# A change to a kernel

A Trainium2 kernel in raw Bass. Each change is traced through the code before it is run; then its result is given, and at the end why.

## The inputs

The reference program's inputs, by name, type and shape:

~~~text
L0_attn_x: float32 [2, 2048, 256]
L0_attn_query_proj: float32 [16, 16, 256]
L0_attn_key_proj: float32 [16, 16, 256]
L0_attn_value_proj: float32 [16, 64, 256]
L0_attn_output_proj: float32 [256, 16, 64]
L0_ffn_w_gate: float32 [704, 256]
L0_ffn_w_up: float32 [704, 256]
L0_ffn_w_down: float32 [256, 704]
L0_c: float32 [2, 256]
L0_wmod: float32 [256, 1536]
~~~

## The kernel

This version passes the check below. Parts that the changes do not touch are left out, as marked.

~~~python
import concourse.bass as bass
from concourse import mybir
from contextlib import ExitStack
F32 = mybir.dt.float32
F16 = mybir.dt.float16
BF16 = mybir.dt.bfloat16
I32 = mybir.dt.int32
F32R = mybir.dt.float32r
ALU = mybir.AluOpType
ACT = mybir.ActivationFunctionType
AX = mybir.AxisListType
B, N, D, H, VD, F = 2, 2048, 256, 16, 64, 704
HV = H * VD
P = 128
NT = N // P
EPS = 1e-5
BELOW_ONE = 1.0 - 2.0 ** -24
SNAP = 1.5 * 2.0 ** 22
# ... lines 19 to 22 left out
GROUP = 4
NG = NT // GROUP
JT = H * NT
JG = JT // GROUP
# ... lines 27 to 30 left out
FCH = 6
TILES = B * NT
QUADS = TILES // GROUP
V_AT, E_AT = 98272, 163808
WV_AT, WO_AT, OST_AT, VP_AT, WGU_AT, WQ_AT, WK_AT = 90080, 81888, 73696, 67552, 56288, 54240, 52192
HI_AT, ST_AT = 48096, 35808
class Tally:
    def __init__(self, sem, step=1):
        self.sem, self.step = sem, step
    def past(self, k):
        return self.sem, self.step * (k + 1)
class Own:
    def __init__(self, sem):
        self.sem, self.n = sem, 0
    def next(self):
        self.n += 1
        return self.sem, self.n
def bank_uses():
    tables, lasts = [], []
# ... lines 50 to 56 stand in the diff
        order += [(("v", 2 * b * NT + n), 2 + n % 2) for n in range(2 * EARLY, 2 * NT)]
        table, last = {}, [None] * 4
        for use, q in order:
# ... lines 60 to 64 left out
def adaln_block(nc, x, cT, wmod, wq, wk, wv, wo, wgu, wd, out):
    ctx = ExitStack()
    with ctx:
        def sb(name, shape, dt=F32):
            return ctx.enter_context(nc.sbuf_tensor(name, shape, dt))
        def place(name, shape, at, dt=F32):
            return nc.alloc_sbuf_tensor_at(name, shape, dt, offset=at)
        def tally(name, step=1):
            return Tally(ctx.enter_context(nc.semaphore(name)), step)
        def own(name):
            return Own(ctx.enter_context(nc.semaphore(name)))
        pe, act, dve, pool, sp = nc.tensor, nc.scalar, nc.vector, nc.gpsimd, nc.sync
# ... lines 77 to 83 stand in the diff
        stk = place("stk", [P, 2, N], ST_AT + 4096, F16)
        wq_hi = place("wq_hi", [P, 2, 256], HI_AT, F32R)
        wk_hi = place("wk_hi", [P, 2, 256], HI_AT + 2048, F32R)
# ... lines 87 to 90 left out
        wguT = place("wguT", [P, 2, 2 * F], WGU_AT)
        wdT = sb("wdT", [P, FCH, D])
        ga = sb("ga", [P, B, D])
        gb = sb("gb", [P, B, D])
# ... lines 95 to 101 left out
        ident = sb("ident", [P, P])
# ... lines 103 to 113 stand in the diff
        fac = sb("fac", [P, 4, GROUP, 2])
        st6 = sb("st6", [P, NG, GROUP, 6])
        mv = sb("mv", [P, NG, GROUP, 2])
        ve = sb("ve", [P, NG, GROUP])
        rstd = sb("rstd", [P, NG, GROUP])
# ... lines 119 to 127 stand in the diff
        undo = sb("undo", [P, 5])
        undo_gu = sb("undo_gu", [P, B])
        wide_max = sb("wide_max", [P, 4, B])
        h_top = sb("h_top", [P, 4])
        h_lift = sb("h_lift", [P, 4])
        h_size = sb("h_size", [P, 4])
        h_undo = sb("h_undo", [P, 4])
# ... lines 135 to 138 left out
        slot = [ctx.enter_context(nc.psum_tensor(f"slot{i}", [P, 1024], F32)) for i in range(3)]
        acc = ctx.enter_context(nc.psum_tensor("acc", [P, 1024], F32))
        quarter = [slot[2][:, 0:512], slot[2][:, 512:1024], acc[:, 0:512], acc[:, 512:1024]]
        def region(tensor, at, *shape):
            size = 1
            for s in shape:
                size *= s
            v = tensor[:, at:at + size]
            if len(shape) == 2:
                return v.rearrange("p (a b) -> p a b", b=shape[1])
            if len(shape) == 3:
                return v.rearrange("p (a b c) -> p a b c", b=shape[1], c=shape[2])
            return v
        def blocks(ap):
            return ap.rearrange("p (a b) -> p a b", b=16)
        def wide(ap, nb):
            return ap.unsqueeze(2).to_broadcast([P, nb, 16])
        wgu_r = region(v_sb, 13568, 11, D)
        wd_r = [region(v_sb, 10752, F), region(v_sb, 10752 + F, F)]
# ... lines 158 to 165 stand in the diff
        hT_lo = [place(f"hT_lo{g}", [P, 2, 512], E_AT + at * 4, F32R) for g, at in enumerate(hT_at)]
        hT_hi = [place(f"hT_hi{g}", [P, 2, 512], E_AT + (at + 1024) * 4, F32R) for g, at in enumerate(hT_at)]
        wq_lo = place("wq_lo", [P, 2, 256], WQ_AT, F32R)
# ... lines 169 to 179 left out
        o_r = place("o_r", [P, 2, 2, 8, 256], V_AT, F32R)
        upper = place("upper", [P, 8, HV], V_AT + 8192 * 4, F32R)
        xi_r = [v_v[:, 8:12, 512 + s * D:512 + (s + 1) * D] for s in range(2)]
# ... lines 183 to 193 stand in the diff
        mix_sq = e_sb[:, 3712:4192].bitcast(BF16)
        mix_q = region(e_sb, 4192, 2, F + D)
        zx = region(e_sb, 6112, D)
        sg = region(e_sb, 7136, 2, F)
        outb = region(e_sb, 10080, 3, D)
        xqT_lo = place("xqT_lo", [P, 2, 2 * P], E_AT + 6368 * 4, F16)
        xqT_hi = place("xqT_hi", [P, 2, 2 * P], WQ_AT, F16)
        hqT_lo = place("hqT_lo", [P, 2, FCH * P], E_AT + 8544 * 4, F16)
        hqT_hi = place("hqT_hi", [P, 2, FCH * P], E_AT + 8544 * 4 + 3072, F16)
# ... lines 203 to 205 left out
        def down_at(i):
            return acc[:, 512:512 + D] if i + 1 < TILES else acc[:, 0:D]
        def mix_range(i):
# ... lines 209 to 215 stand in the diff
        o_out = tally("o_out", 64)
        o_in = [tally(f"o_in{s}", 32) for s in range(2)]
        x_in = [tally(f"x_in{s}", 16) for s in range(2)]
        out_out = [tally(f"out_out{s}", 16) for s in range(3)]
# ... lines 220 to 240 stand in the diff
        dve_own = own("dve_own")
        mod_mm, rows_mm, tok_turned, qk_mm = tally("mod_mm"), tally("rows_mm"), tally("tok_turned"), tally("qk_mm")
        v_mm, gu_turn, dn_turn, scored = tally("v_mm"), tally("gu_turn"), tally("dn_turn"), tally("scored")
        half_attended = tally("half_attended")
        attended, bound_mm, proj_mm, x_turned = tally("attended"), tally("bound_mm"), tally("proj_mm"), tally("x_turned")
        gate_mm, up_mm, h_turned, down_mm = tally("gate_mm"), tally("up_mm"), tally("h_turned"), tally("down_mm")
        rstd2_made = tally("rstd2_made")
        top_made, tops_out, got_tops = tally("top_made"), tally("tops_out", 16), tally("got_tops", 16)
        tops_read, levels_made = tally("tops_read"), tally("levels_made")
# ... lines 250 to 266 left out
        def quarter_of(b, kind, n):
            return quarter[uses[b][kind, n][0]]
# ... lines 269 to 308 left out
        def sync_program():
# ... lines 310 to 317 left out
            for b in range(B):
# ... lines 319 to 332 left out
                for p in range(2):
                    for r in range(4):
                        sp.wait_ge(*part_out[p][r].past(b * NG // 2 + 1))
# ... lines 336 to 355 stand in the diff
                    if j == JT - 8 and b + 1 < B:
                        sp.wait_ge(*vp_made.past(b * JG + JG - 4))
                        for g in range(NG):
                            load_x(b + 1, g)
                    if j in (JT - 8, JT - 4) and b == B - 1:
                        q = (j - JT + 8) // 4
                        sp.wait_ge(*vp_made.past(b * JG + JG - 4 + q))
                        load_heads(q)
                    if j == JT and b == B - 1:
                        sp.wait_ge(*vp_made.past(b * JG + JG - 2))
# ... lines 366 to 370 left out
                        load_stack(b, j // NT + 2)
# ... lines 372 to 378 stand in the diff
                if i % 2 == 1 and i // 2 + 2 < TILES // 2:
# ... lines 380 to 382 left out
            for s in range(3):
                sp.wait_ge(*out_out[s].past((TILES - 1 - s) // 3))
        def products(o, pairs):
            for n, (xl, xh, wl, wh) in enumerate(pairs):
                for m, (a, w) in enumerate(((xh, wh), (xh, wl), (xl, wh))):
                    mm = pe.matmul(o, a, w, start=(n == 0 and m == 0), stop=(n == len(pairs) - 1 and m == 2))
            return mm
# ... lines 390 to 408 left out
        def take_quarter(b, kind, n):
            q, before = uses[b][kind, n]
            if before:
                pe.wait_ge(*quarter_read(before))
            elif b == 0 and q < 2:
                pe.wait_ge(*mod_cols.past(0))
            elif b and q < 2:
                pe.wait_ge(*exped.past(b * UNITS - 1))
            elif b:
                pe.wait_ge(*(took_low if q == 2 else took_high).past(b * H - 1))
            return quarter[q]
# ... lines 420 to 429 left out
        def queries_keys(b, g, r):
# ... lines 431 to 433 left out
            products(o, [(w_lo[:, k, rows * P:(rows + 1) * P], w_hi[:, k, rows * P:(rows + 1) * P],
                          hT_lo[g][:, k, :], hT_hi[g][:, k, :]) for k in range(2)]).then_inc(qk_mm.sem)
        def values(b, i, c):
            g, m = divmod(i, GROUP)
            o = take_quarter(b, "v", 2 * (b * NT + i) + c)
            products(o, [(hT_lo[g][:, k, m * P:(m + 1) * P], hT_hi[g][:, k, m * P:(m + 1) * P],
                          wv_lo[:, k, c * 512:(c + 1) * 512], wv_hi[:, k, c * 512:(c + 1) * 512])
# ... lines 441 to 452 stand in the diff
                k, lo = n // 3, n % 3 * 4
                o = take_quarter(0, "gu", n)
                for j in range(min(4, 11 - lo)):
                    mm = pe.transpose(o[:, j * P:(j + 1) * P], wgu_r[:, lo + j, k * P:(k + 1) * P], ident[:, :])
                mm.then_inc(gu_turn.sem)
# ... lines 458 to 555 left out
        def turn_x(i):
# ... lines 557 to 561 left out
            for k in range(2):
                mm = pe.transpose(acc[:, 768 + k * P:768 + (k + 1) * P],
                                  mix_q[:, (i + 1) % 2, F + k * P:F + (k + 1) * P], ident[:, :])
            mm.then_inc(x_turned.sem)
        def down(i):
# ... lines 567 to 578 stand in the diff
            if i:
                pe.wait_ge(*hq_low.past(i - 1))
            else:
                pe.wait_ge(*x2_made.past(2))
            for c in range(FCH):
                mm = pe.transpose(tp[:, c * P:(c + 1) * P], mix_q[:, (i + 3) % 2, c * P:(c + 1) * P], ident[:, :])
            mm.then_inc(h_turned.sem)
        def gate_up(i):
            pe.wait_ge(*xq_low.past(i))
            if i:
# ... lines 589 to 595 stand in the diff
                    n0 = w * F + c * 352
                    mm = products(gu[w][:, c * 512:c * 512 + 352],
                                  [(xqT_lo[:, i % 2, k * P:(k + 1) * P], xqT_hi[:, i % 2, k * P:(k + 1) * P],
                                    wgu_lo[k][:, n0:n0 + 352], wgu_hi[k][:, n0:n0 + 352]) for k in range(2)])
                mm.then_inc((up_mm if w else gate_mm).sem)
# ... lines 601 to 662 left out
        def part_act(b, g, r):
            n = (b * NG + g) * 4 + r
            act.wait_ge(*qk_mm.past(n))
            if g >= 2 or b:
                act.wait_ge(*part_out[g % 2][r].past((b * NG + g) // 2 - 1))
            if n == 0:
                act.wait_ge(*even_made.past(0))
            act.activation(part_r[g % 2][:, r, 0, :], quarter_of(b, "qk", n), ACT.Copy,
                           scale=even[:, r // 2, r % 2, b:b + 1]).then_inc(part_high.sem)
        def take_values_act(b, i):
# ... lines 673 to 683 stand in the diff
                act.copy(v_sb[:, i * HV + c * 512:i * HV + (c + 1) * 512], quarter_of(b, "v", n)).then_inc(v_act.sem)
# ... lines 685 to 728 left out
        def attend_act(b):
# ... lines 730 to 733 left out
            for j in range(JT + LAG):
# ... lines 735 to 741 left out
                for half in range(2):
# ... lines 743 to 752 left out
                    if half == 0 and j % GROUP == 0 and GROUP <= j <= JT:
                        g = j // GROUP - 1
# ... lines 755 to 770 stand in the diff
            act.activation(mix_sq[:, lo:hi], mix_n[:, lo:hi], ACT.Square, scale=SQUARE).then_inc(mix_squared.sem)
        def stretch(i):
# ... lines 773 to 775 left out
            act.activation(zx, x2_r[:, i % 7, :], ACT.Identity, bias=shift[:, i % 2:i % 2 + 1],
                           scale=rstd[:, i % 2, 0:1]).then_inc(zx_made.sem)
        def take_x(i):
            act.wait_ge(*x_turned.past(i))
            if i >= 2:
# ... lines 781 to 786 stand in the diff
                act.wait_ge(*down_mm.past(i - 2))
            high(hqT_hi[:, i % 2, :], tp[:, 0:768]).then_inc(hq_high.sem)
# ... lines 789 to 795 left out
        def scalar_program():
# ... lines 797 to 804 left out
            for i in range(2, TILES + 4):
                if i <= TILES + 1:
                    take_x(i - 2)
                if i < TILES:
# ... lines 809 to 822 stand in the diff
            sem, n = dve_own.next()
            ins.then_inc(sem)
            dve.wait_ge(sem, n)
        def stats(b, g):
            dve.wait_ge(*got_x[g].past(b))
            for i in range(GROUP):
                ins = dve.bn_stats(st6[:, g, i, :], x_v[:, g * GROUP + i, :])
# ... lines 830 to 845 left out
        def weight_step(b, n):
# ... lines 847 to 851 left out
            if n == 0 and b == 0:
                dve.wait_ge(*got_gu.past(0))
            if n == 0 and b == 1:
                dve.wait_ge(*got_wd.past(0))
                dve.wait_ge(*o_out.past(H - 1))
            if s == 0:
                ins = dve.tensor_reduce(amax, blocks(src), AX.X, ALU.max, apply_absolute_value=True)
# ... lines 859 to 867 stand in the diff
            elif s == 5:
                ins = dve.tensor_scalar(big, big, 1.0, SNAP, ALU.max, ALU.mult)
            elif s == 6:
                ins = dve.tensor_tensor(xn, xn, big, ALU.add)
            elif s == 7:
                ins = dve.tensor_tensor(xn, xn, big, ALU.subtract)
            else:
                dve.tensor_tensor(blocks(src), blocks(xn), wide(scale, nb), ALU.mult).then_inc((dn_quant if b else gu_quant).sem)
# ... lines 876 to 897 stand in the diff
                                     LEAST, None, ALU.max))
            settle(dve.reciprocal(even[:, 1], bound[:, 1]))
            dve.tensor_tensor(bound[:, 0], bound[:, 0], even[:, 1], ALU.mult).then_inc(ratio_made.sem)
# ... lines 901 to 903 left out
            dve.tensor_scalar(even[:, 0], bound[:, 0], 0.25, None, ALU.mult).then_inc(even_made.sem)
# ... lines 905 to 920 left out
        def prepare_dve(b):
            if b == 0:
# ... lines 923 to 928 left out
                normalise(0, 1)
# ... lines 930 to 935 stand in the diff
                    if b == 0 and g == 0 and r == 1:
# ... lines 937 to 952 left out
        def levels():
# ... lines 954 to 963 stand in the diff
            settle(dve.tensor_scalar(peak[:, 3:5], wide_max[:, 2, :], top, None, ALU.mult))
            settle(dve.tensor_scalar(peak[:, :], peak[:, :], LEAST, None, ALU.max))
# ... lines 966 to 976 left out
        def attend_dve(b):
            for j in range(JT + LAG):
# ... lines 979 to 999 left out
                if j == JT + 6 and b + 1 < B:
# ... lines 1001 to 1013 stand in the diff
            q, r = divmod(i, GROUP)
            x2 = x2_r[:, i % 7, :]
# ... lines 1016 to 1021 stand in the diff
            dve.wait_ge(*moments.past(i))
# ... lines 1023 to 1025 left out
        def hidden_product(i):
            dve.wait_ge(*up_mm.past(i))
            dve.wait_ge(*silu_made.past(i))
            dve.scalar_tensor_tensor(mix[:, 0:F].rearrange("p (a b) -> p a b", b=352),
                                     gu[1][:, :].rearrange("p (a b) -> p a b", b=512)[:, :, 0:352],
                                     undo_gu[:, i // NT:i // NT + 1],
                                     sg[:, i % 2, :].rearrange("p (a b) -> p a b", b=352), ALU.mult, ALU.mult).then_inc(hid_mul.sem)
# ... lines 1033 to 1057 stand in the diff
            lo, hi = mix_range(i)
            dve.wait_ge(*mix_squared.past(i - 1))
            dve.scalar_tensor_tensor(mix_n[:, lo:hi], mix_sq[:, lo:hi], FLOOR, mix_n[:, lo:hi],
# ... lines 1061 to 1067 stand in the diff
            dve.wait_ge(*xq_high.past(i))
            b = i // NT
            dve.scalar_tensor_tensor(xqT_lo[:, i % 2, :], acc[:, 768:1024], lift[:, 1 + b:2 + b], xqT_hi[:, i % 2, :],
                                     ALU.mult, ALU.subtract).then_inc(xq_low.sem)
        def low_h(i):
            dve.wait_ge(*hq_high.past(i))
# ... lines 1074 to 1087 stand in the diff
            settle(dve.tensor_scalar(sc4[:, 2], sc4[:, 1], 1.0, None, ALU.add))
            settle(dve.reciprocal(sc4[:, 3], sc4[:, 2]))
            dve.tensor_tensor(sc4[:, 1], sc4[:, 0], sc4[:, 3], ALU.mult).then_inc(c_silu.sem)
# ... lines 1091 to 1093 left out
            dve.tensor_copy(sa[:, :, :], slot[2][:, 0:4].rearrange("p (k b) -> p k b", b=B))
# ... lines 1095 to 1100 stand in the diff
            for b in range(B):
# ... lines 1102 to 1104 left out
            for i in range(2, TILES + 5):
# ... lines 1106 to 1109 left out
                if i <= TILES + 1:
# ... lines 1111 to 1128 stand in the diff
                pool.wait_ge(*made_half.past(0))
            pool.tensor_tensor(rstd[:, g, :], ve[:, g, :], mhalf[:, :], ALU.pow).then_inc(rstd_made.sem)
        def fold_wo(b, c):
            if b == 0 and c == 0:
                pool.wait_ge(*got_wo.past(0))
                pool.wait_ge(*got_rows.past(0))
# ... lines 1135 to 1142 left out
        def split_head(b, h, p):
# ... lines 1144 to 1146 left out
            part = slice(p * 256, (p + 1) * 256)
            sem, n = pool_own.next()
# ... lines 1149 to 1158 stand in the diff
                pool.wait_ge(*ratio_made.past(0))
# ... lines 1160 to 1167 left out
        def attend_pool(b):
            for j in range(JT + LAG):
# ... lines 1170 to 1198 left out
                if j % GROUP == GROUP - 1 and j < JT:
# ... lines 1200 to 1207 left out
                    pool.tensor_scalar(dlt[:, s], dlt[:, s], 0.0, None, ALU.min).then_inc(diff_made.sem)
# ... lines 1209 to 1212 left out
                if j < JT and h and i in (9, 10, 13, 14):
# ... lines 1214 to 1221 stand in the diff
                    inverse_root2(0)
# ... lines 1223 to 1229 left out
        def inverse_root2(i):
# ... lines 1231 to 1241 left out
            pool.tensor_tensor(shift[:, t], nmean[:, t], rstd[:, i % 2, 0:1], ALU.mult).then_inc(rstd2_made.sem)
        def spread_input(i):
            pool.wait_ge(*zx_made.past(i))
            pool.tensor_tensor(zx, zx, cb1[:, i // NT, :], ALU.mult).then_inc(spread.sem)
            pool.wait_ge(*spread.past(i))
# ... lines 1247 to 1252 stand in the diff
            if i >= 5:
                pool.wait_ge(*h_turned.past(i - 5))
# ... lines 1255 to 1267 stand in the diff
            pool.wait_ge(*made_ident.past(0))
# ... lines 1269 to 1281 left out
            inverse_root2(2)
# ... lines 1283 to 1295 stand in the diff
        vector_program()
# ... lines 1297 to 1325 left out
~~~

## The check

Each version is built for the chip and then run in the instruction-level simulator with its race detector on. The run must end, and the outputs must be finite and agree with the reference within bounds. A version can fail by a data race, a semaphore race, a deadlock, NaN or inf, wrong values, a read of memory that it has not written, or a refusal by the build. The simulator fills memory that was never written with NaN and refuses most reads of bytes that still belong to an earlier tile. The race detector takes semaphore waits and drains, with what follows from them, as order. Queue order serves between TensorE's matmuls and transposes, except in the row-tile case below; on another engine it does not order a compute instruction's write after an earlier compute instruction's read, whatever the distance. It also counts as data races, when nothing orders them, two engines on one PSUM bank and 32-partition quadrant, reads included; two matmuls from different row tiles of one tiling mode into one bank and quadrant; and two Pool instructions in which different Q7 cores both read or both write the same 16 partitions, the cores being counted from each operand's start partition. A wait on an engine's compute instruction covers its earlier compute instructions. Most reads of SBUF or PSUM bytes last written under another tensor's name are refused, padding included.

## Change 1, to the kernel above

~~~diff
--- before.py
+++ after.py
@@ -50,7 +50,7 @@
     for b in range(B):
         early = [("qk", (b * NG + g) * 4 + r) for g in range(NG) for r in range(4)]
         early += [("v", 2 * b * NT + n) for n in range(8)]
-        early += [("rows", n) for n in range(2)] if b == 0 else []
+        early += [("rows", 0)] if b == 0 else []
         early += [("v", 2 * b * NT + n) for n in range(8, 2 * EARLY)]
         early += [("gu", n) for n in range(6)] if b == 0 else [("dn", n) for n in range(4)]
         order = [(use, t % 4) for t, use in enumerate(early)]
@@ -77,7 +77,7 @@
         qk_d = nc.dram_tensor("qk_parts", [B, 2, 2, 256, N], F16).ap()
         o_d = nc.dram_tensor("o_heads", [B, 2, HV, N], F32).ap()
         rows_d = nc.dram_tensor("mod_rows", [4, B, D], F32).ap()
-        tops_d = nc.dram_tensor("weight_tops", [B, P, 2], F32).ap()
+        tops_d = nc.dram_tensor("weight_tops", [B, P], F32).ap()
         v_sb = place("v_sb", [P, NT * HV], V_AT)
         e_sb = place("e_sb", [P, ERING * N], E_AT)
         stq = place("stq", [P, 2, N // 2], ST_AT, F16)
@@ -103,11 +103,10 @@
         ost = place("ost", [P, 1024], OST_AT)
         ost_hi = place("ost_hi", [P, 1024], OST_AT + 4096, F32R)
         vp = place("vp", [P, 3, GROUP, 2, VD], VP_AT)
-        nm = sb("nm", [P, 4, GROUP, 2])
-        ssum = sb("ssum", [P, 4, GROUP, 2])
-        dlt = sb("dlt", [P, 4, GROUP, 2])
-        cor = sb("cor", [P, 4, GROUP, 2])
-        wsum = sb("wsum", [P, 4, GROUP, 2])
+        soft = sb("soft", [P, 5 * 8 * GROUP])
+        nm, ssum, dlt, cor, wsum = [soft[:, 8 * GROUP * n:8 * GROUP * (n + 1)].rearrange("p (a b c) -> p a b c", b=GROUP, c=2)
+                                    for n in range(5)]
+        grid = soft[:, 0:120].rearrange("p (a b) -> p a b", b=60)
         tot = sb("tot", [P, 4, GROUP])
         rtot = sb("rtot", [P, 4, GROUP])
         mone = sb("mone", [P, GROUP])
@@ -119,9 +118,10 @@
         mhalf = sb("mhalf", [P, GROUP])
         quarter4 = sb("quarter4", [P, 2, B])
         sc4 = sb("sc4", [P, 4, 2, B])
+        lines = sb("lines", [P, 2, 16, B])
         qs = sb("qs", [P, 3, 88])
         tops = sb("tops", [P, 2 * B])
-        all_tops = sb("all_tops", [P, 2 * P])
+        all_tops = sb("all_tops", [P, P])
         peak = sb("peak", [P, 5])
         size = sb("size", [P, 5])
         lift = sb("lift", [P, 5])
@@ -158,8 +158,9 @@
         w_xn = place("w_xn", [P, 1408], OST_AT)
         w_big = vp[:, :, :, :, :].rearrange("p a b c d -> p (a b c d)")[:, 0:1408]
         wm = region(v_sb, 4480, 2, 1536)
-        mrow = region(v_sb, 12288, 4, D)
+        mrow = region(v_sb, 12288, D)
         tmp = region(v_sb, 10240, 2, D)
+        row_order = (0, 3, 1, 2)
         x_v = region(v_sb, 0, NT, D)
         hT_at = [4096, 6144, 12288, 14336]
         hT = [region(e_sb, at, 2, 512) for at in hT_at]
@@ -183,11 +184,14 @@
         wo_x = place("wo_x", [P, 8, D], WV_AT)
         wo_hi = [upper[:, :, 0:D], place("wo_hi1", [P, 8, D], WV_AT, F32R)]
         wo_lo = [upper[:, :, D:2 * D], place("wo_lo1", [P, 8, D], WO_AT, F32R)]
-        wgu_hi = [place(f"wgu_hi{k}", [P, 2 * F], ST_AT + k * 2816, F16) for k in range(2)]
-        wgu_lo = [place(f"wgu_lo{k}", [P, 2 * F], ST_AT + 5632 + k * 2816, F16) for k in range(2)]
-        wdb = [place("wdb0", [P, FCH, D], HI_AT), region(e_sb, 10848, FCH, D)]
-        wdb_hi = [place(f"wdb_hi{i}", [P, FCH, D], at, F16) for i, at in enumerate((VP_AT, E_AT + 12384 * 4))]
-        wdb_lo = [place(f"wdb_lo{i}", [P, FCH, D], at + 3072, F16) for i, at in enumerate((VP_AT, E_AT + 12384 * 4))]
+        wgu_at = [HI_AT, WGU_AT]
+        wgu_hi = [place(f"wgu_hi{k}", [P, 2 * F], at, F16) for k, at in enumerate(wgu_at)]
+        wgu_lo = [place(f"wgu_lo{k}", [P, 2 * F], at + 2816, F16) for k, at in enumerate(wgu_at)]
+        wd_fold = place("wd_fold", [P, D], WQ_AT + 1024)
+        wdb_hi = [place("wdb_hi0", [P, FCH, D], WGU_AT + 5632, F16), place("wdb_hi1", [P, FCH, D], E_AT + 12384 * 4, F16)]
+        wd_lo_main = [place("wdb_lo0", [P, FCH - 1, D], WGU_AT + 8704, F16), place("wdb_lo1", [P, FCH - 1, D], E_AT + 13152 * 4, F16)]
+        wd_lo_last = [place("wdb_lo_last0", [P, D], HI_AT + 5632, F16), place("wdb_lo_last1", [P, D], E_AT + 13792 * 4, F16)]
+        wdb_lo = [[wd_lo_main[i][:, c, :] for c in range(FCH - 1)] + [wd_lo_last[i][:, :]] for i in range(B)]
         x2_r = region(e_sb, 0, 7, D)
         mix = region(e_sb, 1792, F + D)
         mix_n = region(e_sb, 2752, F + D)
@@ -209,7 +213,7 @@
             return 0 if 0 <= i - 3 < TILES else F, F + D if 0 <= i - 1 < TILES else F
         got_c, got_mod, got_mod2 = tally("got_c", 16), tally("got_mod", 16), tally("got_mod2", 16)
         got_qkw, got_wv, got_wo = tally("got_qkw", 32), tally("got_wv", 16), tally("got_wo", 16)
-        got_gu, got_wd, rows_out, got_rows = tally("got_gu", 16), tally("got_wd", 32), tally("rows_out", 16), tally("got_rows", 64)
+        got_gu, got_wd, rows_out, got_rows = tally("got_gu", 16), tally("got_wd", 32), tally("rows_out", 64), tally("got_rows", 64)
         got_x = [tally(f"got_x{g}", 16) for g in range(NG)]
         part_out = [[tally(f"part_out{p}_{r}", 16) for r in range(4)] for p in range(2)]
         stack_in = [tally(f"stack_in{s}", 128) for s in range(2)]
@@ -220,21 +224,23 @@
         made_ident, made_half, rstd_made, wv_low = tally("made_ident"), tally("made_half"), tally("rstd_made"), tally("wv_low")
         diff_made, vp_made = tally("diff_made"), tally("vp_made")
         wsq_made, root_made = tally("wsq_made"), tally("root_made")
-        wo_split, wd_folded, spread = tally("wo_split"), tally("wd_folded"), tally("spread")
+        wo_split, spread = tally("wo_split"), tally("spread")
+        gu_split, wd_split = tally("gu_split"), tally("wd_split")
         head_split = tally("head_split")
         input_made, in_scaled, hid_scaled = tally("input_made"), tally("in_scaled"), tally("hid_scaled")
         pool_own = own("pool_own")
         c_exp, wqk_high, wv_high, tok_out = tally("c_exp"), tally("wqk_high"), tally("wv_high"), tally("tok_out")
         part_high, v_act, gu_turned = tally("part_high"), tally("v_act"), tally("gu_turned")
         dn_turned, exped, cor_made, took_high = tally("dn_turned"), tally("exped"), tally("cor_made"), tally("took_high")
-        wgu_high, wdb_high, xq_high, hq_high = tally("wgu_high"), tally("wdb_high"), tally("xq_high"), tally("hq_high")
+        xq_high, hq_high = tally("xq_high"), tally("hq_high")
         silu_made, mix_squared, zx_made = tally("silu_made"), tally("mix_squared"), tally("zx_made")
         c_silu, mod_cols, xn_made, var_made = tally("c_silu"), tally("mod_cols"), tally("xn_made"), tally("var_made")
         part_low, wqk_low, tok_low, v_dve = tally("part_low"), tally("wqk_low"), tally("tok_low"), tally("v_dve")
         most_made, ratio_made, even_made = tally("most_made"), tally("ratio_made"), tally("even_made")
+        lines_made = tally("lines_made")
         rows_read, rows_made, gu_quant, dn_quant = tally("rows_read"), tally("rows_made"), tally("gu_quant"), tally("dn_quant")
         maxed, took_low = tally("maxed"), tally("took_low")
-        wgu_low, wdb_low, x2_made, moments = tally("wgu_low"), tally("wdb_low"), tally("x2_made"), tally("moments")
+        x2_made, moments, down_taken, last_made = tally("x2_made"), tally("moments"), tally("down_taken"), tally("last_made")
         var2_made, hid_mul, out_made = tally("var2_made"), tally("hid_mul"), tally("out_made")
         mix_normal, mix_added, mix_snapped = tally("mix_normal"), tally("mix_added"), tally("mix_snapped")
         xq_low, hq_low = tally("xq_low"), tally("hq_low")
@@ -336,20 +342,18 @@
                 load_stack(b, 0)
                 load_stack(b, 1)
                 if b == 0:
-                    sp.wait_ge(*rows_made.past(1))
-                    sp.dma_start(rows_d.rearrange("v b d -> b v d"), mrow[0:B, :, :]).then_inc(rows_out.sem, 16)
-                sp.wait_ge(*top_made.past(2 * b + 1))
-                sp.dma_start(tops_d[b], tops[:, 2 * b:2 * b + 2]).then_inc(tops_out.sem, 16)
-                if b:
-                    sp.wait_ge(*tops_read.past(b - 1))
-                sp.wait_ge(*tops_out.past(b))
-                sp.dma_start(all_tops[:, :].rearrange("p (q n) -> p q n", n=2),
-                             tops_d[b:b + 1].to_broadcast([P, P, 2])).then_inc(got_tops.sem, 16)
+                    sp.wait_ge(*rows_made.past(0))
+                    for t, v in enumerate(row_order):
+                        sp.dma_start(rows_d[v], mrow[32 * t:32 * t + B, :]).then_inc(rows_out.sem, 16)
+                    sp.wait_ge(*top_made.past(0))
+                    sp.dma_start(tops_d[0].unsqueeze(1), tops[:, 0:1]).then_inc(tops_out.sem, 16)
                 for j in range(JT + LAG):
                     if j == NT and b == 0:
                         sp.wait_ge(*rows_out.past(0))
                         for v, t in enumerate((ga, sbr, cb1, gb)):
                             sp.dma_start(t[:, :, :], rows_d[v:v + 1].to_broadcast([P, B, D])).then_inc(got_rows.sem, 16)
+                        sp.wait_ge(*tops_out.past(0))
+                        sp.dma_start(all_tops[:, :], tops_d[0:1].to_broadcast([P, P])).then_inc(got_tops.sem, 16)
                     if j == ERING and b == B - 1:
                         sp.wait_ge(*v_mm.past(2 * B * NT - 1))
                         sp.dma_start(wo_s[:, :, :], wo.rearrange("(k p) n -> p k n", p=P)).then_inc(got_wo.sem, 16)
@@ -372,7 +376,7 @@
             for i in range(TILES + 5):
                 if i >= 5:
                     t = i - 5
-                    sp.wait_ge(*out_made.past(t))
+                    sp.wait_ge(*(out_made.past(t) if t + 1 < TILES else last_made.past(0)))
                     sp.dma_start(out_t[t], outb[:, t % 3, :]).then_inc(out_out[t % 3].sem, 16)
                 if i == 10:
                     store_head(B - 1, H - 1)
@@ -441,12 +445,13 @@
                          for k in range(2)]).then_inc(v_mm.sem)
         def mod_rows_pe():
             pe.wait_ge(*got_mod2.past(0))
-            for n in range(2):
-                o = take_quarter(0, "rows", n)
-                for k in range(2):
-                    mm = pe.matmul(o[0:B, :], sc4[:, 1, k, :], wm[:, k, 512 + n * 512:1024 + n * 512],
-                                   start=(k == 0), stop=(k == 1))
-                mm.then_inc(rows_mm.sem)
+            pe.wait_ge(*lines_made.past(0))
+            o = take_quarter(0, "rows", 0)
+            for k in range(2):
+                for t, v in enumerate(row_order):
+                    mm = pe.matmul(o[32 * t:32 * t + 32, 0:D], lines[:, k].rearrange("p a b -> p (a b)"),
+                                   wm[:, k, 512 + v * D:512 + (v + 1) * D], start=(k == 0), stop=(k == 1))
+            mm.then_inc(rows_mm.sem)
         def turn_gate_up():
             pe.wait_ge(*gu_quant.past(1))
             for n in range(6):
@@ -567,12 +572,12 @@
             b = i // NT
             pe.wait_ge(*hq_low.past(i))
             if i % NT == 0:
-                pe.wait_ge(*wdb_low.past(b))
+                pe.wait_ge(*wd_split.past(b * FCH + FCH - 1))
             if i == TILES - 1:
                 pe.wait_ge(*x2_made.past(TILES - 1))
             elif i:
-                pe.wait_ge(*out_made.past(i - 1))
-            products(down_at(i), [(hqT_lo[:, i % 2, c * P:(c + 1) * P], hqT_hi[:, i % 2, c * P:(c + 1) * P], wdb_lo[b][:, c, :],
+                pe.wait_ge(*down_taken.past(i - 1))
+            products(down_at(i), [(hqT_lo[:, i % 2, c * P:(c + 1) * P], hqT_hi[:, i % 2, c * P:(c + 1) * P], wdb_lo[b][c],
                                    wdb_hi[b][:, c, :]) for c in range(FCH)]).then_inc(down_mm.sem)
         def turn_h(i):
             pe.wait_ge(*hid_scaled.past(i))
@@ -589,7 +594,7 @@
                 pe.wait_ge(*hid_mul.past(i - 1))
                 pe.wait_ge(*silu_made.past(i - 1))
             else:
-                pe.wait_ge(*wgu_low.past(1))
+                pe.wait_ge(*gu_split.past(7))
                 pe.wait_ge(*x2_made.past(1))
             for w in range(2):
                 for c in range(2):
@@ -673,11 +678,18 @@
             if i == 0:
                 act.wait_ge(*normalised(b, NG - 1))
             if b == 0 and i == 4:
-                act.wait_ge(*rows_mm.past(1))
+                act.wait_ge(*rows_mm.past(0))
             if b == 0 and i == 10:
-                act.wait_ge(*rows_made.past(1))
+                act.wait_ge(*rows_made.past(0))
             if b == 0 and i == 12:
                 act.wait_ge(*rows_out.past(0))
+            if b and i == 2:
+                act.wait_ge(*top_made.past(1))
+                act.dma_start(tops_d[1].unsqueeze(1), tops[:, 2:3]).then_inc(tops_out.sem, 16)
+            if b and i == 4:
+                act.wait_ge(*tops_read.past(0))
+                act.wait_ge(*tops_out.past(1))
+                act.dma_start(all_tops[:, :], tops_d[1:2].to_broadcast([P, P])).then_inc(got_tops.sem, 16)
             for c in range(2 if i < EARLY else 1):
                 n = 2 * (b * NT + i) + c
                 act.wait_ge(*v_mm.past(n))
@@ -755,16 +767,10 @@
                         act.wait_ge(*diff_made.past(b * JG + g))
                         act.activation(cor[:, g % 4], dlt[:, g % 4], ACT.Exp).then_inc(cor_made.sem)
                 if j == JT + 2 and b == B - 1:
-                    act.wait_ge(*vp_made.past(B * JG - 1))
                     act.wait_ge(*levels_made.past(0))
-                    for k in range(2):
-                        act.activation(wgu_hi[k][:, :], wguT[:, k, :], ACT.Copy, scale=lift[:, 0:1]).then_inc(wgu_high.sem)
                     stretch(0)
                     square(1)
                     stretch(1)
-        def split_down_act(b):
-            act.wait_ge(*wd_folded.past(b * FCH + FCH - 1))
-            act.activation(wdb_hi[b][:, :, :], wdb[b][:, :, :], ACT.Copy, scale=lift[:, 3 + b:4 + b]).then_inc(wdb_high.sem)
         def square(i):
             lo, hi = mix_range(i)
             act.wait_ge(*mix_normal.past(i - 1))
@@ -781,6 +787,12 @@
                 act.wait_ge(*up_mm.past(i - 2))
             b = i // NT
             act.activation(xqT_hi[:, i % 2, :], acc[:, 768:1024], ACT.Copy, scale=lift[:, 1 + b:2 + b]).then_inc(xq_high.sem)
+        def take_down(i):
+            act.wait_ge(*down_mm.past(i))
+            if i >= 3:
+                act.wait_ge(*out_out[i % 3].past(i // 3 - 1))
+            act.activation(outb[:, i % 3, :], down_at(i), ACT.Copy,
+                           scale=h_undo[:, (i + 3) % 4:(i + 3) % 4 + 1]).then_inc(down_taken.sem)
         def take_h(i):
             act.wait_ge(*h_turned.past(i))
             if i >= 2:
@@ -809,14 +821,12 @@
                     stretch(i)
                 if i >= 4:
                     take_h(i - 4)
+                if i >= 5:
+                    take_down(i - 5)
                 if i <= TILES + 2:
                     square(i)
                 if i <= TILES + 1:
                     silu(i - 2)
-                if i == 2:
-                    split_down_act(0)
-                if i == NT:
-                    split_down_act(1)
         def low(eng, dst, full, hi):
             return eng.tensor_tensor(dst, full, hi.bitcast(F32), ALU.subtract)
         def settle(ins):
@@ -859,9 +869,12 @@
             elif s == 1:
                 ins = dve.tensor_scalar(scale, amax, 1.0 / 6.0, 1e-12, ALU.mult, ALU.max)
             elif s == 2:
-                dve.tensor_reduce(tops[:, 2 * b + part:2 * b + part + 1], amax, AX.X, ALU.max).then_inc(top_made.sem)
+                dve.tensor_reduce(tops[:, 2 * b + part:2 * b + part + 1], amax, AX.X, ALU.max)
                 ins = dve.reciprocal(inv, scale)
             elif s == 3:
+                if part:
+                    dve.tensor_tensor(tops[:, 2 * b:2 * b + 1], tops[:, 2 * b:2 * b + 1], tops[:, 2 * b + 1:2 * b + 2],
+                                      ALU.max).then_inc(top_made.sem)
                 ins = dve.scalar_tensor_tensor(blocks(xn), blocks(src), BELOW_ONE, wide(inv, nb), ALU.mult, ALU.mult)
             elif s == 4:
                 ins = dve.tensor_scalar(big.bitcast(I32), xn.bitcast(I32), EXPONENT, None, ALU.bitwise_and)
@@ -876,22 +889,16 @@
                 return
             settle(ins)
         def mod_rows_dve():
-            for n in range(2):
-                o = quarter_of(0, "rows", n)[0:B]
-                dve.wait_ge(*rows_mm.past(n))
-                if n == 0:
-                    dve.tensor_copy(mrow[0:B, 1, :], o[:, 256:512])
-                    src, gate = o[:, 0:256], mrow[0:B, 0, :]
-                else:
-                    dve.tensor_scalar(mrow[0:B, 2, :], o[:, 0:256], 1.0, None, ALU.add)
-                    src, gate = o[:, 256:512], mrow[0:B, 3, :]
-                sign, size = tmp[0:B, 0, :], tmp[0:B, 1, :]
-                settle(dve.tensor_scalar(sign, src, 0.0, 2.0, ALU.is_ge, ALU.mult))
-                dve.scalar_tensor_tensor(size, sign, -1.0, src, ALU.add, ALU.mult).then_inc(rows_read.sem)
-                dve.wait_ge(*rows_read.past(n))
-                settle(dve.tensor_scalar(size, size, 0.25, None, ALU.max))
-                dve.scalar_tensor_tensor(gate, sign, -1.0, size, ALU.add, ALU.mult).then_inc(rows_made.sem)
-                dve.wait_ge(*rows_made.past(n))
+            o = quarter_of(0, "rows", 0)
+            dve.wait_ge(*rows_mm.past(0))
+            dve.tensor_copy(mrow[64:96, :], o[64:96, 0:D])
+            dve.tensor_scalar(mrow[96:128, :], o[96:128, 0:D], 1.0, None, ALU.add)
+            sign, size, gate, src = tmp[0:64, 0, :], tmp[0:64, 1, :], mrow[0:64, :], o[0:64, 0:D]
+            settle(dve.tensor_scalar(sign, src, 0.0, 2.0, ALU.is_ge, ALU.mult))
+            dve.scalar_tensor_tensor(size, sign, -1.0, src, ALU.add, ALU.mult).then_inc(rows_read.sem)
+            dve.wait_ge(*rows_read.past(0))
+            settle(dve.tensor_scalar(size, size, 0.25, None, ALU.max))
+            dve.scalar_tensor_tensor(gate, sign, -1.0, size, ALU.add, ALU.mult).then_inc(rows_made.sem)
         def level():
             dve.wait_ge(*bound_mm.past(0))
             settle(dve.tensor_scalar(bound[:, :, :, :], slot[1][:, 0:8].rearrange("p (o r b) -> p o r b", r=2, b=B),
@@ -930,6 +937,9 @@
                 level()
                 stats(0, 2)
             step = 0
+            if b:
+                dve.wait_ge(*got_tops.past(0))
+                dve.tensor_reduce(peak[:, 0:1], all_tops[:, :], AX.X, ALU.max).then_inc(tops_read.sem)
             for g in range(NG):
                 for r in range(4):
                     part_dve(b, g, r)
@@ -954,10 +964,8 @@
             top = wide_max[:, 3, 0:1]
             dve.wait_ge(*got_rows.past(0))
             for n, rows in enumerate((cb1, sbr, gb)):
-                dve.tensor_reduce(wide_max[:, n, :], rows[:, :, :], AX.X, ALU.max, apply_absolute_value=True)
-            dve.wait_ge(*got_tops.past(0))
-            dve.tensor_reduce(peak[:, 0:1], all_tops[:, :], AX.X, ALU.max).then_inc(tops_read.sem)
-            dve.wait_ge(*tops_read.past(0))
+                ins = dve.tensor_reduce(wide_max[:, n, :], rows[:, :, :], AX.X, ALU.max, apply_absolute_value=True)
+            settle(ins)
             dve.scalar_tensor_tensor(peak[:, 1:3], wide_max[:, 0, :], float(D) ** 0.5, wide_max[:, 1, :], ALU.mult, ALU.add)
             dve.wait_ge(*got_tops.past(1))
             settle(dve.tensor_reduce(top, all_tops[:, :], AX.X, ALU.max))
@@ -1001,13 +1009,11 @@
                     low_tokens(b + 1, 1)
                     normalise(b + 1, 3)
                 if j == JT + 2 and b == B - 1:
-                    dve.wait_ge(*wgu_high.past(1))
                     dve.wait_ge(*attended.past(B * JT - 5))
+                    dve.wait_ge(*vp_made.past(B * JG - 1))
                     dve.wait_ge(*got_rows.past(0))
                     for i in range(2):
                         token_moments(i)
-                        dve.scalar_tensor_tensor(wgu_lo[i][:, :], wguT[:, i, :], lift[:, 0:1], wgu_hi[i][:, :],
-                                                 ALU.mult, ALU.subtract).then_inc(wgu_low.sem)
                     mix_normalise(1)
                     mix_snap(1)
         def token_moments(i):
@@ -1016,6 +1022,8 @@
             dve.wait_ge(*proj_mm.past(i))
             if r == 0:
                 dve.wait_ge(*x_in[q % 2].past(q // 2))
+            if i >= 7:
+                dve.wait_ge(*out_made.past(i - 7))
             dve.tensor_tensor(x2, xi_r[q % 2][:, r, :], proj[i], ALU.add).then_inc(x2_made.sem)
             dve.wait_ge(*x2_made.past(i))
             dve.bn_stats(st6[:, 0, 0, :], x2).then_inc(moments.sem)
@@ -1033,25 +1041,25 @@
         def mix_normalise(i):
             lo, hi = mix_range(i)
             b0, b1 = lo // 16, hi // 16
-            amax, scale, inv = qs[:, 0, b0:b1], qs[:, 1, b0:b1], qs[:, 2, b0:b1]
+            amax, scale, inv = qs[:, 0, b0:b1], grid[:, i % 2, b0:b1], qs[:, 2, b0:b1]
             if lo == 0:
                 dve.wait_ge(*hid_mul.past(i - 3))
             if hi > F:
                 dve.wait_ge(*input_made.past(i - 1))
             settle(dve.tensor_reduce(amax, blocks(mix[:, lo:hi]), AX.X, ALU.max, apply_absolute_value=True))
-            if i >= 2:
-                dve.wait_ge(*in_scaled.past(min(i - 2, TILES - 1)))
-            if i >= 4:
-                dve.wait_ge(*hid_scaled.past(i - 4))
             settle(dve.tensor_scalar(scale, amax, 1.0 / 6.0, 1e-12, ALU.mult, ALU.max))
             if lo == 0:
-                dve.tensor_reduce(h_top[:, i % 4:i % 4 + 1], qs[:, 1, 0:44], AX.X, ALU.max)
+                dve.tensor_reduce(h_top[:, i % 4:i % 4 + 1], grid[:, i % 2, 0:44], AX.X, ALU.max)
             settle(dve.reciprocal(inv, scale))
             if lo == 0:
                 top = h_top[:, i % 4:i % 4 + 1].bitcast(I32)
                 dve.tensor_scalar(h_lift[:, i % 4:i % 4 + 1].bitcast(I32), top, EXPONENT, EXPONENT,
                                   ALU.bitwise_xor, ALU.bitwise_and)
                 dve.tensor_scalar(h_size[:, i % 4:i % 4 + 1].bitcast(I32), top, EXPONENT, None, ALU.bitwise_and)
+            if i >= 2:
+                dve.wait_ge(*in_scaled.past(min(i - 2, TILES - 1)))
+            if i >= 4:
+                dve.wait_ge(*hid_scaled.past(i - 4))
             dve.scalar_tensor_tensor(blocks(mix_n[:, lo:hi]), blocks(mix[:, lo:hi]), BELOW_ONE, wide(inv, b1 - b0),
                                      ALU.mult, ALU.mult).then_inc(mix_normal.sem)
         def mix_snap(i):
@@ -1061,7 +1069,7 @@
                                      ALU.add, ALU.add).then_inc(mix_added.sem)
             dve.wait_ge(*mix_added.past(i - 1))
             if lo == 0:
-                dve.tensor_scalar(qs[:, 1, 0:44], qs[:, 1, 0:44], h_lift[:, i % 4:i % 4 + 1], 2.0 ** 11, ALU.mult, ALU.mult)
+                dve.tensor_scalar(grid[:, i % 2, 0:44], grid[:, i % 2, 0:44], h_lift[:, i % 4:i % 4 + 1], 2.0 ** 11, ALU.mult, ALU.mult)
             dve.scalar_tensor_tensor(mix_n[:, lo:hi], mix_sq[:, lo:hi], FLOOR, mix_n[:, lo:hi],
                                      ALU.add, ALU.subtract, reverse1=True).then_inc(mix_snapped.sem)
         def low_x(i):
@@ -1074,14 +1082,9 @@
             dve.tensor_tensor(hqT_lo[:, i % 2, :], tp[:, 0:768], hqT_hi[:, i % 2, :], ALU.subtract).then_inc(hq_low.sem)
         def finish(i):
             dve.wait_ge(*down_mm.past(i))
-            if i >= 3:
-                dve.wait_ge(*out_out[i % 3].past(i // 3 - 1))
+            dve.wait_ge(*out_out[i % 3].past(i // 3 - 1))
             dve.scalar_tensor_tensor(outb[:, i % 3, :], down_at(i), h_undo[:, (i + 3) % 4:(i + 3) % 4 + 1], x2_r[:, i % 7, :],
-                                     ALU.mult, ALU.add).then_inc(out_made.sem)
-        def split_down_dve(b):
-            dve.wait_ge(*wdb_high.past(b))
-            dve.scalar_tensor_tensor(wdb_lo[b][:, :, :], wdb[b][:, :, :], lift[:, 3 + b:4 + b], wdb_hi[b][:, :, :],
-                                     ALU.mult, ALU.subtract).then_inc(wdb_low.sem)
+                                     ALU.mult, ALU.add).then_inc(last_made.sem)
         def vector_program():
             dve.wait_ge(*got_c.past(0))
             dve.wait_ge(*c_exp.past(0))
@@ -1095,6 +1098,7 @@
             dve.tensor_scalar(a1[:, :, :], slot[2][:, 4:8].rearrange("p (k b) -> p k b", b=B),
                               1.0, None, ALU.add).then_inc(mod_cols.sem)
             dve.wait_ge(*mod_cols.past(0))
+            dve.tensor_copy(lines[:, :, :, :], sc4[:, 1].unsqueeze(2).to_broadcast([P, 2, 16, B])).then_inc(lines_made.sem)
             dve.scalar_tensor_tensor(most[:, 0], a1[:, :, :], float(D), a1[:, :, :], ALU.mult, ALU.mult)
             settle(dve.tensor_tensor(most[:, 1], sa[:, :, :], sa[:, :, :], ALU.mult))
             dve.tensor_tensor(most[:, 0], most[:, 0], most[:, 1], ALU.add).then_inc(most_made.sem)
@@ -1111,18 +1115,14 @@
                     low_x(i - 2)
                 if 4 <= i < TILES + 4 and i != TILES + 2:
                     low_h(i - 4)
-                if i >= 5:
+                if i - 5 == TILES - 1:
                     finish(i - 5)
+                if i <= TILES + 2:
+                    mix_snap(i)
                 if i + 1 < TILES:
                     token_moments(i + 1)
-                if i <= TILES + 2:
-                    mix_snap(i)
                 if i == TILES + 2:
                     low_h(i - 4)
-                if i == 3:
-                    split_down_dve(0)
-                if i == NT:
-                    split_down_dve(1)
         def inverse_root(b, g):
             pool.wait_ge(*var_made.past(b * NG + g))
             if b == 0 and g == 0:
@@ -1149,10 +1149,37 @@
             pool.tensor_copy(ost_hi[:, part], ost[:, part]).then_inc(sem)
             pool.wait_ge(sem, n)
             low(pool, ost[:, part].bitcast(F32R), ost[:, part], ost_hi[:, part]).then_inc(head_split.sem)
+        def split_gate_up(n):
+            k, cols = n // 4, slice(n % 4 * 352, (n % 4 + 1) * 352)
+            if n == 0:
+                pool.wait_ge(*levels_made.past(0))
+                pool.wait_ge(*qk_mm.past(2 * NG * 4 - 1))
+            if n == 4:
+                pool.wait_ge(*gu_split.past(3))
+            sem, m = pool_own.next()
+            pool.tensor_scalar(wguT[:, k, cols], wguT[:, k, cols], lift[:, 0:1], None, ALU.mult).then_inc(sem)
+            pool.wait_ge(sem, m)
+            sem, m = pool_own.next()
+            pool.tensor_copy(wgu_hi[k][:, cols], wguT[:, k, cols]).then_inc(sem)
+            pool.wait_ge(sem, m)
+            pool.tensor_tensor(wgu_lo[k][:, cols], wguT[:, k, cols], wgu_hi[k][:, cols], ALU.subtract).then_inc(gu_split.sem)
         def fold_wd(b, c):
             if b == 0 and c == 0:
                 pool.wait_ge(*dn_turned.past(5))
-            pool.tensor_tensor(wdb[b][:, c, :], wdT[:, c, :], gb[:, b, :], ALU.mult).then_inc(wd_folded.sem)
+                pool.wait_ge(*gu_split.past(7))
+            if c == 0:
+                sem, n = pool_own.next()
+                pool.tensor_scalar(gb[:, b, :], gb[:, b, :], lift[:, 3 + b:4 + b], None, ALU.mult).then_inc(sem)
+                pool.wait_ge(sem, n)
+            if b or c:
+                pool.wait_ge(*wd_split.past(b * FCH + c - 1))
+            sem, n = pool_own.next()
+            pool.tensor_tensor(wd_fold[:, :], wdT[:, c, :], gb[:, b, :], ALU.mult).then_inc(sem)
+            pool.wait_ge(sem, n)
+            sem, n = pool_own.next()
+            pool.tensor_copy(wdb_hi[b][:, c, :], wd_fold[:, :]).then_inc(sem)
+            pool.wait_ge(sem, n)
+            pool.tensor_tensor(wdb_lo[b][c], wd_fold[:, :], wdb_hi[b][:, c, :], ALU.subtract).then_inc(wd_split.sem)
         def prepare_pool(b):
             if b == 0:
                 inverse_root(0, 1)
@@ -1214,8 +1241,10 @@
                     split_head(b, h - 1, (9, 10, 13, 14).index(i))
                 if b == B - 1 and i in (1, 2, 5, 6):
                     k = 4 * h + (1, 2, 5, 6).index(i)
-                    if 4 <= k < 4 + FCH:
-                        fold_wd(0, k - 4)
+                    if 2 <= k < 10:
+                        split_gate_up(k - 2)
+                    if 20 <= k < 20 + FCH:
+                        fold_wd(0, k - 20)
                     if 36 <= k < 52:
                         fold_wo(*divmod(k - 36, 8))
                 if j == JT + 2 and b == B - 1:
@@ -1247,6 +1276,9 @@
             if i:
                 pool.wait_ge(*mix_normal.past(i - 1))
             pool.tensor_tensor(mix[:, F:F + D], zx, sbr[:, i // NT, :], ALU.add).then_inc(input_made.sem)
+        def add_out(i):
+            pool.wait_ge(*down_taken.past(i))
+            pool.tensor_tensor(outb[:, i % 3, :], outb[:, i % 3, :], x2_r[:, i % 7, :], ALU.add).then_inc(out_made.sem)
         def scale_mix(i):
             lo, hi = mix_range(i)
             pool.wait_ge(*mix_snapped.past(i - 1))
@@ -1255,13 +1287,13 @@
             if hi > F:
                 if i >= 3:
                     pool.wait_ge(*x_turned.past(i - 3))
-                pool.tensor_tensor(blocks(mix_q[:, i % 2, F:hi]), blocks(mix_n[:, F:hi]), wide(qs[:, 1, 44:60], 16),
+                pool.tensor_tensor(blocks(mix_q[:, i % 2, F:hi]), blocks(mix_n[:, F:hi]), wide(grid[:, i % 2, 44:60], 16),
                                    ALU.mult).then_inc(in_scaled.sem)
             if lo == 0:
                 b = (i - 3) // NT
                 pool.tensor_scalar(h_undo[:, i % 4:i % 4 + 1], h_size[:, i % 4:i % 4 + 1], undo[:, 3 + b:4 + b], 2.0 ** -12,
                                    ALU.mult, ALU.mult)
-                pool.tensor_tensor(blocks(mix_q[:, i % 2, 0:F]), blocks(mix_n[:, 0:F]), wide(qs[:, 1, 0:44], 44),
+                pool.tensor_tensor(blocks(mix_q[:, i % 2, 0:F]), blocks(mix_n[:, 0:F]), wide(grid[:, i % 2, 0:44], 44),
                                    ALU.mult).then_inc(hid_scaled.sem)
         def gpsimd_program():
             pool.memset(ident[:, :], 0.0).then_inc(made_ident.sem)
@@ -1283,13 +1315,17 @@
             for i in range(2, TILES + 3):
                 if i < TILES:
                     spread_input(i)
+                if i >= 5:
+                    add_out(i - 5)
                 scale_mix(i)
                 if i + 1 < TILES:
                     inverse_root2(i + 1)
-                if 4 <= i < 4 + FCH:
-                    fold_wd(1, i - 4)
+                if 4 <= i < 4 + 2 * FCH and i % 2 == 0:
+                    fold_wd(1, (i - 4) // 2)
                 if 5 <= i < 9:
                     split_head(B - 1, H - 1, i - 5)
+            for i in range(TILES - 2, TILES - 1):
+                add_out(i)
         sync_program()
         tensor_program()
         scalar_program()
~~~

### Trace

1. Hunks in order.
- `bank_uses`: one "rows" use in place of two.
- `tops_d` becomes [B, P], `all_tops` [P, P].
- `nm..wsum` become views of `soft` [P,160]; `grid` = `soft[:, 0:120]`; new `lines`.
- `mrow` becomes [P, D] at v_sb 12288.
- `wgu_hi/lo`, `wdb_hi`, `wdb_lo`, `wd_fold` get new addresses.
- Tallies: `rows_out` step 64; new `gu_split`, `wd_split`, `lines_made`, `down_taken`, `last_made`.
- SP: four row DMAs, column DMA of tops for b=0; last store waits `last_made`.
- PE: four column-tile matmuls for rows; new waits in `down`, `gate_up`.
- ACT: tops DMAs for b=1, `take_down`; splits removed.
- DVE: combined top, new `mod_rows_dve`, moved tops read, `grid` as scale, `finish` for the last tile only, `mix_snap` before `token_moments`.
- Pool: `split_gate_up`, rewritten `fold_wd`, `add_out`.

2. Rows. `lines` is [P,2,16,B], so `lines[:, k]` is 32 columns and output row r is batch r%2. Quadrant t holds v = (0,3,1,2)[t]. Each group has `start` at k==0 in its own quadrant; the Trainium skill, PSUM — Partial Sum Buffer, states groups in different quadrants of one bank are independent. All four read partitions 0-127, so one row tile. Gates: old v=0 and v=3, now partitions 0-63. Copy v=1 at 64-95, +1 v=2 at 96-127. This matches the old mapping. `rows_made.past(0)` covers the two earlier DVE writes; four DMAs give 64. `sc4[:, 1]` is settled by `dve.wait_ge(*mod_cols.past(0))` before the `lines` copy. `quarter_read` is left out.

3. Tops. `amax` with abs is per partition; at s==3, part 1, the max combines columns 2b and 2b+1. The s==2 reduce is covered by `settle(ins)` on the reciprocal. `top_made` now counts once per b; waits are past(0) (SP) and past(1) (ACT). `tops[:, 0:1]` to `tops_d[0].unsqueeze(1)` is [128,1] on both sides. `tops_out`: can SP's wait for 16 be met by ACT's increment? ACT's DMA follows `top_made.past(1)`, in prepare b=1, after attention b=0, which needs progress past j=NT, but SP's wait at j==NT precedes `load_x(1, g)` at j == JT-8 on SP; b=1 values depend on that x. Ordered. `got_tops`: ACT's second load waits `tops_read.past(0)`, which follows DVE's `got_tops.past(0)`. Closed. `peak[:, 0:1]` is read in `levels` after several settles.

4. Addresses. `wgu_hi[0]` 48096-50912, `wgu_lo[0]` 50912-53728, `wdb_lo_last0` 53728-54240. These cover `wq_hi`, `wk_hi` (48096-52192) and WK_AT 52192-54240. `split_gate_up(0)` waits `qk_mm.past(31)`, the last of B·NG·4 = 32. `wgu_hi[1]` 56288-59104 and `wgu_lo[1]` 59104-61920 overlay `wguT[:, 0]` (5632 bytes), freed by `gu_split.past(3)`. `wdb_hi0` 61920-64992, `wdb_lo0` 64992-67552 overlay `wguT[:, 1]`, freed by `gu_split.past(7)` in `fold_wd(0,0)`. No wguT read follows the overwrite of its bytes. `wd_fold` 55264-56288 lies in `wq_lo`; `xqT_hi` takes 54240-55264. Disjoint, and ordered after qk through Pool's wait.

5. b=1 down weights: `wdb_hi1` words 12384-13152, `wdb_lo1` 13152-13792, last 13792-13920; the old hi/lo spanned 12384-13920. The old writers were ACT and DVE at i==NT; now Pool writes at i=4..14. The old Pool wrote `wdb[1]` at 10848-12384 at i=4..9. Are e_sb words 12384-13920 still read by attention at i=4? Pool at i≥2 has waited on `zx_made`, issued by ACT after all exps, and `mix_snapped`. PE's reads of the e ring: DVE waits only `attended.past(B*JT-5)` early, but `scale_mix(4)` waits `x_turned.past(1)`, a PE instruction after attention in queue order. Closed before `fold_wd(1,0)`.

6. `split_gate_up` schedule: k = 4h+index, k=2..9, first at b=1, h=0, i=5. It waits `levels_made.past(0)`. Where `levels()` is called is left out. The old `fold_wd(0)` began at k=4 with no `lift`. If levels ran late in attention, Pool would block at j=5 and DVE with it; the printed lines do not show this. `levels` needs `got_tops.past(1)`, issued in prepare b=1 at i=4, ahead of attention. Likewise `dn_turned.past(5)` is unchanged.

7. `gb` is now scaled in place by Pool after `levels_made`, which covers DVE's reduce of `gb`. Product `wdT·gb·lift` equals the old one for a power-of-two lift. `wd_fold` reuse waits `wd_split.past(prev)`. Pool operands all start at partition 0. F16 output from Pool copy and subtract in SBUF: 2-byte aligned; mixed F32/F16 inputs are converted in the fp32 path.

8. `grid` over `soft` words 0-119 covers nm, ssum, dlt and most of cor. First write is `mix_normalise(1)` at j=JT+2, slot 1, columns 44:60, words 104-119, in `cor` (96-127). The new `vp_made.past(B*JG-1)` orders Pool's last readers of `cor` and implies ACT's last write. DVE's own writes of `nm` precede several settles. Pool's tail use of `wsum` (128-159) is outside grid. A later Pool read of nm..cor after the last `vp_made` is not shown.

9. Scale ring. `mix_normalise(i)` writes `grid[:, i%2]`; the last readers were `scale_mix(i-2)`. `mix_normalise(i-1)` waited `in_scaled.past(i-3)` (from `scale_mix(i-2)`) and `hid_scaled.past(i-5)` (index i-5 comes from `scale_mix(i-2)`, as hidden starts at i=3 with index 0). At i=34: normalise(33) waited `in_scaled.past(31)`, `hid_scaled.past(29)` from `scale_mix(32)`. Closed. `mix_n` write keeps its waits.

10. `take_down(i)` reads `acc[:, 512:768]`, partitions 0-127. `acc[:, 768:1024]` lies in the same 2 KiB bank (columns 512-1023). Users of it: PE `turn_x`, ACT `take_x`, DVE `low_x`. Previously DVE's `finish` and `low_x` shared a queue. Now ACT at iteration i runs `take_x(i-2)` then `take_down(i-5)`; DVE runs `low_x(i-2)` after `xq_high.past(i-2)`. Is `take_down(i-5)` ordered with `low_x(i-2)`? It waits `down_mm.past(i-5)`; `down(i-5)` waits `hq_low.past(i-5)`, from DVE iteration i-1, before `low_x(i-2)`. Does PE order supply it? `gate_up(i-2)` waits `xq_low.past(i-2)`. If `down(i-5)` follows `gate_up(i-2)` on PE, it is ordered. But `silu(i-2)` follows `take_down(i-5)` in the same iteration, and `take_h(i-4)` precedes it. In the old code `finish(i-5)` followed `low_x(i-2)` and `low_h(i-4)`, and ACT's `take_x` had to be kept from `finish` and PE's `down` from `low_x`, so `down(i-5)` must already be ordered against `low_x(i-2)` and `take_x(i-2)`: either after `xq_low(i-2)` or before `turn_x(i-2)`. The PE loop is left out.

11. Case after: `take_down` is ordered after `low_x(i-2)`; `turn_x(i-1)` formerly waited for DVE's `finish(i-5)`, by waits in lines 557-561, unchanged, or by following `down(i-4)`. `out_made.past` still implies `down_taken`. A wait via later DVE events (`hq_low`, `mix_snapped`) no longer covers ACT's read by DVE's order alone. `turn_x(i-1)` needs `in_scaled` from `scale_mix(i)`, which Pool issues after `add_out(i-5)`, which waits `down_taken.past(i-5)`. Closed. Case before: old `finish(i-5)` after `low_x(i-2)` allows it, and then ACT's read races `low_x(i-2)`. The special case `down_at(31)` in the other bank does not decide between them.

12. Tail. `take_down(i-5)` for i<36 reaches tile 30; `add_out` covers 0-29 and 30; `finish(31)` waits `out_out[1].past(9)`, tile 28. `h_undo[(i+3)%4]` is rewritten by `scale_mix(i+7)`, after `add_out(i)` at iteration i+5. `x2_r` reuse waits `out_made.past(i-7)`: `token_moments(i+1)` needs `add_out(i-6)`, Pool iteration i-1, no cycle. `h_undo` write precedes `hid_scaled`, so `down_mm` covers it.

13. No fault is shown by printed lines. The riskiest new access is ACT's `take_down` read of the upper `acc` bank; `add_out`'s `pool.wait_ge(*down_taken.past(i))` ahead of `scale_mix` closes it against `turn_x`, while its order against `low_x` rests on the unprinted PE loop. A race there is the leading alternative; the forecast is a pass.

Verdict before the run: it passes the check (chance of passing: 57 in 100).

### Result

The version failed with a data race.

~~~text
PsumBankConflict: PSUM bank conflict (core 0): DVE READ(acc) and the earlier Activation READ(acc) both use PSUM bank 7, partitions 0-31, and nothing orders them: the earlier instruction is Activation instruction #1340 and engine DVE is only synchronized with Activation instructions through #1337.
Prior Instruction I-17394 : ACT Activation wait:S[down_mm]>=1 out=[dt.float32@e_sb_50_set+10080:[[16384, 128], [1, 256]]] in=[dt.float32@acc_set+512:[[1024, 128], [1, 256]], 0, dt.float32@h_undo_set+3:[[4, 128], [1, 1]], 0] func=ActivationFunctionType.Copy  update:S[down_taken]++1
Current Instruction I-20559 : DVE TensorScalarPtr wait:S[xq_high]>=4 out=[dt.float16@xqT_lo_92_set+256:[[512, 128], [1, 256]]] in=[dt.float32@acc_set+768:[[1024, 128], [1, 256]], dt.float32@lift_set+1:[[5, 128], [1, 1]], dt.float16@xqT_hi_93_set+256:[[512, 128], [1, 256]]] op0=AluOpType.mult reverse0=False op1=AluOpType.subtract reverse1=False apply_transpose=False is_tensor_scalar_addr=False is_scalar_tensor_tensor=True is_tensor_tensor_scan=False negate_second_output=False  update:S[xq_low]++1
~~~

## Trying a fix

Step 10 found this race, in the case it left open: the message's ACT instruction #1340 is `take_down(0)`, and DVE's instruction waiting for `xq_high` 4 is `low_x(3)`. DVE knows ACT only through #1337, so `low_x(i)` needs `down_taken.past(i - 3)`.

~~~diff
--- before.py
+++ after.py
@@ -1074,4 +1074,6 @@
                                      ALU.add, ALU.subtract, reverse1=True).then_inc(mix_snapped.sem)
         def low_x(i):
+            if i >= 3:
+                dve.wait_ge(*down_taken.past(i - 3))
             dve.wait_ge(*xq_high.past(i))
             b = i // NT
~~~

From `low_x(3)` to `low_x(31)` each read of bank 7 now follows the read that ACT issues in the same iteration. `take_down` stays after `take_x`, whose wait on `x_turned` keeps it behind PE's transpose. The risk is a deadlock if `take_h(i + 1 - 3)` needed `xq_low.past(i)`, but that would have ordered the two reads. A later fault in the second batch's weights may still be hidden. A pass is likely. Chance of passing: 80 in 100.

The patched version passed the check.

The run confirms that the added wait orders each later `low_x` behind `take_down`, and that it closes no cycle; the patched version was not run on a chip. It cures the fault and keeps the read on ACT. It gives up letting `low_x(3)` and later ones start before `take_h(i - 2)` and `take_down(i - 3)` finish. The printed lines show no second place that needs the same wait.

## Why change 1 failed

The rule is in the Trainium skill, PSUM — Partial Sum Buffer: two engines may not touch one bank and quadrant at once, reads against reads and disjoint columns included. In the passing kernel both reads were DVE instructions, and `finish` came after `low_x`'s wait on `xq_high`, which kept it clear of `take_x`.

A chip would be harmed where the reads overlap: that page reports error 1004 and wrong data for colliding readers.

The trace in hindsight. Steps 10 and 11 asked the right question and stated the failure under "Case before". Step 13 named this race as the leading alternative and went wrong in forecasting a pass. A pass needed a favourable case, such as `down(i-5)` issued after `gate_up(i-2)`, which no printed line supports.

The PE loop is left out, so certainty was not available. The printed waits still pointed to the race. `take_down` waits on `down_mm` and `out_out` only. `low_x` waited on `xq_high` only. `down(i-5)` waits `hq_low.past(i-5)`, which in DVE's order follows `low_x(i-3)` but comes before `low_x(i-2)`. The old protection, one engine for both reads, was removed with no wait added in its place. Step 13 cited `down_taken`, which closes the pair with `turn_x` but not the one with `low_x`; the patched version makes `low_x` wait on it too.

To carry over. When a PSUM read moves to another engine, list every other user of the same bank and quadrant, readers of disjoint columns included, and find a semaphore chain for each cross-engine pair. A pair that only the shared engine used to keep apart stays open until such a chain is shown.
